# A change to a kernel

A Trainium2 kernel in raw Bass. Each change is traced through the code before it is run; then its result is given, and at the end why.

## The inputs

From the reference program:

~~~python
kernel_name = 'mk_perceiver_d1_seqx_r8_8b3013'
~~~

The reference program's inputs, by name, type and shape:

~~~text
x: float32 [16, 32, 128]
ctx_1024: float32 [16, 512, 128]
mask_1x1xSxS2_fk1: float32 [1, 1, 32, 512]
L0_xattn_wq_w: float32 [128, 128]
L0_xattn_wq_b: float32 [128]
L0_xattn_wk_w: float32 [128, 128]
L0_xattn_wk_b: float32 [128]
L0_xattn_wv_w: float32 [128, 128]
L0_xattn_wv_b: float32 [128]
L0_xattn_wo_w: float32 [128, 128]
L0_xattn_wo_b: float32 [128]
L0_attn_W_in: float32 [512, 128]
L0_attn_conv_w: float32 [256, 1, 4]
L0_attn_conv_b: float32 [256]
L0_attn_Wx: float32 [96, 256]
L0_attn_Wdt: float32 [256, 64]
L0_attn_bdt: float32 [256]
L0_attn_A_log: float32 [256, 16]
L0_attn_D: float32 [256]
L0_attn_conv_w_b: float32 [256, 1, 4]
L0_attn_conv_b_b: float32 [256]
L0_attn_Wx_b: float32 [96, 256]
L0_attn_Wdt_b: float32 [256, 64]
L0_attn_bdt_b: float32 [256]
L0_attn_A_b_log: float32 [256, 16]
L0_attn_D_b: float32 [256]
L0_attn_W_out: float32 [128, 256]
L0_ffn_gate_w: float32 [16, 128]
L0_ffn_ws_in: float32 [128, 128]
L0_ffn_vs_in: float32 [128, 128]
L0_ffn_ws_out: float32 [128, 128]
L0_ffn_e_win: float32 [16, 128, 64]
L0_ffn_e_vin: float32 [16, 128, 64]
L0_ffn_e_wout: float32 [16, 64, 128]
~~~

## The kernel

This version passes the check below. Parts that the changes do not touch are left out, as marked.

~~~python
from contextlib import ExitStack
import concourse.bass as bass
from concourse import mybir
F32 = mybir.dt.float32
F32R = mybir.dt.float32r
BF16 = mybir.dt.bfloat16
ALU = mybir.AluOpType
ACT = mybir.ActivationFunctionType
AX = mybir.AxisListType
P = 128
EPS = 1e-5
NEG_BIG = -1e9
def perceiver_block(nc: bass.Bass, a: dict, out: bass.AP):
    B, S, D = a["x"].shape
    K = a["ctx_1024"].shape[1]
    T = B * S
    TT = T // P
    H = 16
    DH = D // H
    G = 4
    HG = H // G
    KC = K // P
    DI = a["L0_attn_W_in"].shape[0] // 2
    NH = DI // P
    N = a["L0_attn_A_log"].shape[1]
    R = a["L0_attn_Wdt"].shape[1]
    TAPS = a["L0_attn_conv_w"].shape[2]
    PAD = TAPS - 1
    E, _, HE = a["L0_ffn_e_win"].shape
    TOPK = 4
    EP = E * HE // P
    SCALE = float(DH) ** -0.5
    PAIRS = B // 2
    NP = N // 2
    DIRS = 2
    assert T == 512 and D == P and HG * S == P and K == 512 and 2 * N == 32
    with ExitStack() as ctx:
        def sb(name, shape, dt=F32):
            return ctx.enter_context(nc.sbuf_tensor(name, shape, dt))
        def sem(name):
            return ctx.enter_context(nc.semaphore(name))
        duo = [ctx.enter_context(nc.psum_tensor(f"duo{i}", [P, 2, 512], F32)) for i in range(4)]
        bank = [duo[i // 2][:, i % 2, :] for i in range(8)]
# ... lines 44 to 60 left out
        mask_neg = sb("mask_neg", [P, KC, P])
# ... lines 62 to 73 left out
        a_log = sb("a_log", [P, DIRS, NH, N])
        a_exp = sb("a_exp", [P, DIRS, NH, N])
        a_neg = sb("a_neg", [P, DIRS, NH, N])
        d_skip = sb("d_skip", [P, DIRS, NH])
        gate_rows = sb("gate_rows", [E, D])
        gate_w = sb("gate_w", [P, E])
        ws_in = sb("ws_in", [P, P])
        vs_in = sb("vs_in", [P, P])
        ws_out = sb("ws_out", [P, D])
        e_win = sb("e_win", [P, E, HE])
        e_vin = sb("e_vin", [P, E, HE])
        e_wout = sb("e_wout", [P, EP, D])
        x_rows = sb("x_rows", [P, TT, D])
        xb_rows = sb("xb_rows", [P, TT, D])
        x1_rows = sb("x1_rows", [P, TT, D])
        x2_rows = sb("x2_rows", [P, TT, D])
        y_rows = sb("y_rows", [P, TT, D])
        norm_rows = sb("norm_rows", [P, TT, D])
        norm_cols = sb("norm_cols", [P, T])
        stats = sb("stats", [P, TT, 6])
        moments = sb("moments", [P, TT, 2])
# ... lines 95 to 99 left out
        def two(name, shape):
            t = sb(name, [P, 2, *shape])
            return t, [t[:, u] for u in range(2)]
        ctx_rows_all, ctx_rows = two("ctx_rows", [KC, D])
        ctx_cols = sb("ctx_cols", [P, K])
        HALF = P // 2
        k_high = [sb(f"k_high{u}", [P, K], F32R) for u in range(2)]
# ... lines 107 to 127 left out
        dt_low = sb("dt_low", [R, DIRS, T])
        bc_parts = [sb(f"bc_parts{d}", [P, T], BF16) for d in range(DIRS)]
        bc_rest = sb("bc_rest", [P, DIRS, T])
        bc_mid = sb("bc_mid", [P, DIRS, T], BF16)
        feed_all = sb("feed", [P, 2, NH * T])
        state_all = sb("state", [P, 2, NH * T])
        read_all = sb("read", [P, 2, NH * T])
        sp_pos = probs_t_all[:, 0].rearrange("p g c m -> p (g c m)").rearrange("p (d h t) -> p d h t", d=DIRS, h=NH)
        dt_cols = sb("dt_cols", [P, DIRS, NH, T])
        dtu = sb("dtu", [P, DIRS, NH, T])
        w_conv_rows = dt_cols[:, 0, :, :].rearrange("p h (j m) -> p h j m", j=TAPS)
        w_conv = state_all[:, 0, :].rearrange("p (h j m) -> p h j m", h=NH, j=TAPS)
        b_wide = [sb(f"b_wide{u}", [P, T]) for u in range(2)]
        both = lambda t: t.rearrange("p (h t) -> p h t", h=NH)
        feed, state, read = ([t[:, u, :] for u in range(2)] for t in (feed_all, state_all, read_all))
        states = state + [t.rearrange("p u k -> p (u k)") for t in (masked_all, probs_all)]
        flat = lambda t: t.rearrange("p u c d -> p (u c d)")
        sp_abs, sp_exp, sp_ln = ([both(t[:, 1, :]), both(other)] for t, other in (
            (feed_all, flat(ctx_rows_all)), (state_all, flat(v_rows_all)),
            (read_all, probs_t_all[:, 1, 0:2].rearrange("p g c m -> p (g c m)"))))
        gated = probs_t_all[:, 1, 0:2].rearrange("p g c m -> p g (c m)")
        skip_parts = [both(t.rearrange("p u k -> p (u k)")) for t in (masked_all, probs_all)]
        gates = sb("gates", [P, TT, E])
        beats, ties = (t[:, :, :].rearrange("p u k -> p (u k)").rearrange("p (t e f) -> p t e f", t=TT, e=E)
                       for t in (masked_all, probs_all))
        rank = sb("rank", [P, TT, E])
        kept = sb("kept", [P, TT, E])
        kept_sum = sb("kept_sum", [P, TT])
        kept_inv = sb("kept_inv", [P, TT])
        combine = sb("combine", [P, TT, E])
        comb_parts = sb("comb_parts", [P, T], BF16)
        comb_mid = bc_mid[0:E, 0, :]
        comb_rest = bc_rest[0:E, 0, :]
        act_in, v_in = [q_cols, heads_cols], b_wide
        mixed = [t[:, u, h * T:(h + 1) * T] for t in (feed_all, state_all, read_all) for u in range(2) for h in range(NH)]
        hidden = [v_rows_all[:, u].rearrange("p c d -> p (c d)") for u in range(2)]
        x_in, attn_w_in, out_w_in, mask_loaded, mamba_w_in, ffn_w_in = (
            sem(n) for n in ("x_in", "attn_w_in", "out_w_in", "mask_loaded", "mamba_w_in", "ffn_w_in"))
        ctx_in = [sem("ctx_in0"), sem("ctx_in1")]
        out_written = sem("out_written")
        consts_step, ident_built, consts_built, pads_cleared, bo_added = (
            sem(n) for n in ("consts_step", "ident_built", "consts_built", "pads_cleared", "bo_added"))
        picks_spread, groupmask_built, mask_scaled, a_ready = (
            sem(n) for n in ("picks_spread", "groupmask_built", "mask_scaled", "a_ready"))
        dve_step, act_step = sem("dve_step"), sem("act_step")
        ln_moments, ln_rstd, ln_rows, ln_turned, ln_cols = (
            sem(n) for n in ("ln_moments", "ln_rstd", "ln_rows", "ln_turned", "ln_cols"))
        weights_turned, weights_kept = sem("weights_turned"), sem("weights_kept")
        q_projected, q_ready, q_split, q_parts_kept, q_blocked = (
            sem(n) for n in ("q_projected", "q_ready", "q_split", "q_parts_kept", "q_blocked"))
        ctx_turned, ctx_kept, k_projected, k_ready, v_projected, v_ready = (
            sem(n) for n in ("ctx_turned", "ctx_kept", "k_projected", "k_ready", "v_projected", "v_ready"))
        k_low_ready, k_moved = sem("k_low_ready"), [sem("k_moved0"), sem("k_moved1")]
        bv_added = sem("bv_added")
        scores_done, masked_ready, probs_ready, p_turned, pt_even, pt_odd = (
            sem(n) for n in ("scores_done", "masked_ready", "probs_ready", "p_turned", "pt_even", "pt_odd"))
        inv_ready, attended, own_step, heads_ready = (
            sem(n) for n in ("inv_ready", "attended", "own_step", "heads_ready"))
        attn_out, x_done, z_done, z_kept, z_ready = (
            sem(n) for n in ("attn_out", "x_done", "z_done", "z_kept", "z_ready"))
        conv_done, u_ready = ([sem(f"{n}{d}") for d in range(DIRS)] for n in ("conv_done", "u_ready"))
        low_done, dt_low_kept, bc_done, bc_high, bc_rested, bc_middle, bc_split = (
            sem(n) for n in ("low_done", "dt_low_kept", "bc_done", "bc_high", "bc_rested", "bc_middle", "bc_split"))
        dt_raw, abs_ready, exp_ready, ln_ready, pos_ready, dt_ready, dtu_ready = (
            sem(n) for n in ("dt_raw", "abs_ready", "exp_ready", "ln_ready", "pos_ready", "dt_ready", "dtu_ready"))
        sp_summed = [sem(f"sp_summed{d}") for d in range(DIRS)]
        taps_in, conv_turned, conv_kept, conv_step, b_kept = (
            sem(n) for n in ("taps_in", "conv_turned", "conv_kept", "conv_step", "b_kept"))
        b_spread, c_spread, decayed, fed, scanned, was_read, summed, skip_ready = (
            sem(n) for n in ("b_spread", "c_spread", "decayed", "fed", "scanned", "was_read", "summed",
                             "skip_ready"))
        skip_summed = sem("skip_summed")
        halves_done, gated_ready, mamba_out, x2_ready = (
            sem(n) for n in ("halves_done", "gated_ready", "mamba_out", "x2_ready"))
        gate_done, gates_ready, combine_ready, combine_turned, comb_split = (
            sem(n) for n in ("gate_done", "gates_ready", "combine_ready", "combine_turned", "comb_split"))
        h_done, h_act, v_kept, h_mixed, h_ready, comb_spread, h_used, y_ready = (
            sem(n) for n in ("h_done", "h_act", "v_kept", "h_mixed", "h_ready", "comb_spread", "h_used",
                             "y_ready"))
        score_bank, turn_bank, proj_bank, out_bank, v_bank = bank[0:2], bank[2:4], bank[4:6], bank[6], bank[7]
        rows_of = lambda t: t.rearrange("b s d -> (b s) d").rearrange("(t p) d -> p t d", p=P)
        column = lambda v: v.rearrange("(p o) -> p o", o=1)
        halves = lambda v: v.rearrange("(h p) -> p h", p=P)
        MAMBA = [("L0_attn_conv_w", "L0_attn_conv_b", "L0_attn_Wx", "L0_attn_Wdt", "L0_attn_bdt",
# ... lines 212 to 214 left out
        ATTN_LOADS, OUT_LOADS, MAMBA_LOADS, FFN_LOADS = 5, 3, 2 + 8 * DIRS, 7
        block = ctx.enter_context(nc.Block())
        @block.sync
        def _(sp):
            def load_ctx(b, u, late):
                if late:
                    sp.wait_ge(ctx_turned, b - 1)
                src = a["ctx_1024"][bass.ds(b, 1)].rearrange("o (p c) d -> (o p) c d", c=KC)
                sp.dma_start(ctx_rows[u][:, :, :], src).then_inc(ctx_in[u], 16)
# ... lines 224 to 234 left out
            def move_k(b, u):
                sp.wait_ge(k_ready, b + 1)
                sp.dma_start(k_mix[u][HALF:P, 0, :].bitcast(F32), k_high[u][0:HALF, :].bitcast(F32)).then_inc(k_moved[u], 16)
                sp.dma_start(k_mix[u][0:HALF, 1, :].bitcast(F32), k_high[u][HALF:P, :].bitcast(F32)).then_inc(k_moved[u], 16)
            for u in range(2):
                load_ctx(2 + u, u, True)
# ... lines 241 to 245 left out
            sp.dma_start(w_out_rows[:, :], a["L0_attn_W_out"]).then_inc(mamba_w_in, 16)
            for d, (cw, cb, wx, wd, bd, al, ds) in enumerate(MAMBA):
                sp.dma_start(wx_rows[:, d, :], a[wx]).then_inc(mamba_w_in, 16)
                sp.dma_start(wdt_rows[:, d, :, :], a[wd].rearrange("(h p) r -> p h r", p=P)).then_inc(mamba_w_in, 16)
# ... lines 250 to 253 left out
                sp.dma_start(d_skip[:, d, :], halves(a[ds]), allow_slow_non_contiguous=True).then_inc(mamba_w_in, 16)
                sp.dma_start(gate_rows[:, :], a["L0_ffn_gate_w"]).then_inc(mamba_w_in, 16) if d == 0 else \
                    sp.dma_start(ws_out[:, :], a["L0_ffn_ws_out"]).then_inc(mamba_w_in, 16)
            with sp.Fori(2, PAIRS) as i:
                for u in range(2):
                    load_ctx(2 * i + u, u, True)
                    move_k(2 * i - 2 + u, u)
            for u in range(2):
                move_k(B - 2 + u, u)
            sp.dma_start(e_win[:, :, :], a["L0_ffn_e_win"].rearrange("e d h -> d e h")).then_inc(ffn_w_in, 16)
            sp.dma_start(e_vin[:, :, :], a["L0_ffn_e_vin"].rearrange("e d h -> d e h")).then_inc(ffn_w_in, 16)
            sp.dma_start(e_wout[:, :, :], a["L0_ffn_e_wout"].rearrange("(j e) h d -> (e h) j d", j=EP)).then_inc(ffn_w_in, 16)
            sp.dma_start(ws_in[:, :], a["L0_ffn_ws_in"]).then_inc(ffn_w_in, 16)
            sp.dma_start(vs_in[:, :], a["L0_ffn_vs_in"]).then_inc(ffn_w_in, 16)
            sp.wait_ge(y_ready, 1)
            sp.dma_start(rows_of(out), y_rows[:, :, :]).then_inc(out_written, 16)
            sp.wait_ge(out_written, 16)
        @block.gpsimd
        def _(pool):
            built = [0]
            def link(ins):
                built[0] += 1
                ins.then_inc(consts_step, 1)
                pool.wait_ge(consts_step, built[0])
            def where(t, pattern, base, step, compare, fill):
                return nc.gpsimd.affine_select(out=t, in_=t, compare_op=compare, fill=fill, base=base,
                                               pattern=pattern, channel_multiplier=step)
# ... lines 281 to 316 left out
                               bo[:, :].unsqueeze(1).to_broadcast([P, TT, D]), ALU.add).then_inc(bo_added, 1)
            pool.wait_ge(mamba_w_in, 16 * MAMBA_LOADS)
            for h in range(NH):
                pool.tensor_tensor(w_conv_rows[:, h, :, :],
                                   w_in_rows[:, h, :].unsqueeze(1).to_broadcast([P, TAPS, D]),
                                   conv_w[:, 0, h, :].unsqueeze(2).to_broadcast([P, TAPS, D]),
                                   ALU.mult).then_inc(taps_in, 1)
            pool.tensor_copy(pick_bc[:, :, :], pick[:, :].unsqueeze(2).to_broadcast([P, 2 * N, P])).then_inc(picks_spread, 1)
            pool.tensor_copy(pick_ex[:, :, :], pick[:, 0:E].unsqueeze(2).to_broadcast([P, E, HE])).then_inc(picks_spread, 1)
            for d in (1, 0):
                pool.wait_ge(u_ready[d], NH)
                pool.tensor_tensor(skip_parts[d], u_cols[:, d, :, :],
                                   d_skip[:, d, :].unsqueeze(2).to_broadcast([P, NH, T]), ALU.mult).then_inc(skip_ready, 1)
            def sum_softplus(d, halves):
                for h in halves:
                    pool.wait_ge(pos_ready, NH * d + h + 1)
                    pool.wait_ge(ln_ready, NH * d + h + 1)
                    pool.tensor_tensor(sp_pos[:, d, h, :], sp_pos[:, d, h, :], sp_ln[d][:, h, :],
                                       ALU.add).then_inc(sp_summed[d], 1)
            def feed_states(d, k, u, late):
                pool.wait_ge(b_kept, k + 1)
                if late:
                    pool.wait_ge(scanned, k - 1)
                pool.tensor_tensor(both(feed[u]), dtu[:, d, :, :],
                                   b_wide[u][:, :].unsqueeze(1).to_broadcast([P, NH, T]), ALU.mult).then_inc(fed, 1)
            sum_softplus(0, [1])
            pool.wait_ge(bc_middle, 1)
            pool.wait_ge(sp_summed[0], 1)
            pool.tensor_tensor(bc_parts[0][64:96, :], bc_rest[64:96, 0, :], bc_mid[64:96, 0, :],
                               ALU.subtract).then_inc(bc_split, 1)
            for d in range(DIRS):
                pool.wait_ge(dtu_ready, NH * (d + 1))
# ... lines 349 to 361 left out
        def _(pe):
            def keep_warm(to, products):
                for _ in range(products):
                    pe.matmul(to[:, 0:P], ident[:, :], ident[:, :], start=True, stop=True)
            def turn_norm(n):
                to = bank[(2, 1, 5)[n]]
                for t in range(TT):
                    pe.wait_ge(ln_rows, TT * n + t + 1)
                    last = pe.transpose(to[:, t * P:(t + 1) * P], norm_rows[:, t, :], ident[:, :])
                last.then_inc(ln_turned, 1)
            def turn_ctx(b, u, i, late):
                pe.wait_ge(ctx_in[u], 16 * (i + 1))
                if late:
                    pe.wait_ge(ctx_kept, b)
                for c in range(KC):
                    last = pe.transpose(proj_bank[0][:, c * P:(c + 1) * P], ctx_rows[u][:, c, :], ident[:, :])
                last.then_inc(ctx_turned, 1)
            def project_k(b):
                pe.wait_ge(ctx_kept, b + 1)
                pe.wait_ge(k_low_ready, b)
                pe.matmul(proj_bank[1][:, :], wk[:, :], ctx_cols[:, :], start=True, stop=True).then_inc(k_projected, 1)
            def project_v(b, late):
                if late:
                    pe.wait_ge(v_ready, b)
                for c in range(KC):
                    last = pe.matmul(v_bank[:, c * P:(c + 1) * P], ctx_cols[:, c * P:(c + 1) * P],
                                     wv[:, :], start=True, stop=True)
                last.then_inc(v_projected, 1)
            def score(b, u, i, g, late):
                if g == 0:
                    pe.wait_ge(q_blocked, b + 1)
                    pe.wait_ge(k_ready, b + 1)
                    pe.wait_ge(k_low_ready, b + 1)
                    pe.wait_ge(k_moved[u], 32 * (i + 1))
                if late or g >= 2:
                    pe.wait_ge(masked_ready, G * b + g - 1)
                pe.matmul(score_bank[g % 2][:, :], q_block[u][:, g * HG:(g + 1) * HG, :],
                          k_high[u][:, :], start=True, stop=False)
                pe.matmul(score_bank[g % 2][:, :], q_mix[u][:, g * HG:(g + 1) * HG, :],
                          k_mix[u][:, g // 2, :], start=False, stop=True).then_inc(scores_done, 1)
            def turn_p(b, g, late):
                pe.wait_ge(probs_ready, G * b + g + 1)
                if late or g >= 2:
                    pe.wait_ge((pt_even, pt_odd)[g % 2], 2 * b + g // 2)
                for c in range(KC):
                    last = pe.transpose(turn_bank[g % 2][:, c * P:(c + 1) * P],
                                        probs[g % 2][:, c * P:(c + 1) * P], ident[:, :])
                last.then_inc(p_turned, 1)
# ... lines 410 to 422 left out
            def turn_weights():
# ... lines 424 to 427 left out
                W = R + 2 * N
# ... lines 429 to 449 left out
            project_v(0, False)
            pe.wait_ge(ln_cols, 1)
            pe.matmul(bank[3][:, :], wq[:, :], norm_cols[:, :], start=True, stop=True).then_inc(q_projected, 1)
            turn_ctx(1, 1, 0, True)
            project_k(1)
# ... lines 455 to 495 left out
            turn_norm(1)
            pe.wait_ge(ln_cols, 2)
            here = norm_pad[:, :, PAD:PAD + S]
            pe.wait_ge(weights_kept, 4)
# ... lines 500 to 507 left out
            def project_z(h):
                pe.matmul(bank[4 + h], w_in[:, NH + h, :], here, start=True, stop=True).then_inc(z_done, 1)
            def project_u(d):
                pe.wait_ge(u_ready[d], NH)
                for h in range(NH):
                    last = pe.matmul(bank[6 + d][0:R, :], wx_dt[:, d, h, :], u_cols[:, d, h, :],
                                     start=(h == 0), stop=(h == NH - 1))
                last.then_inc(low_done, 1)
                pe.wait_ge(z_kept, d + 1)
                for h in range(NH):
                    last = pe.matmul(bank[4 + d], wx_bc[:, d, h, :, :], u_cols[:, d, h, :],
                                     start=(h == 0), stop=(h == NH - 1))
                last.then_inc(bc_done, 1)
            def project_dt(d):
                pe.wait_ge(dt_low_kept, d + 1)
                for h in range(NH):
                    pe.matmul(bank[2 * d + h], wdt[:, d, h, :], dt_low[:, d, :],
                              start=True, stop=True).then_inc(dt_raw, 1)
# ... lines 526 to 531 left out
            pe.wait_ge(bc_split, 1)
            pe.matmul(bank[4], pick_bc[:, 0, :], bc_parts[0][:, :], start=True, stop=True).then_inc(b_spread, 1)
            project_dt(1)
            def spread_b(d, n, k):
                pe.wait_ge(b_kept, k)
                pe.matmul(bank[4], pick_bc[:, bass.ds(n, 1), :].rearrange("p o m -> p (o m)"),
                          bc_parts[d][:, :], start=True, stop=True).then_inc(b_spread, 1)
            def spread_c(d, n, k):
                pe.wait_ge(was_read, k)
                pe.matmul(bank[5], pick_bc[:, bass.ds(n + N, 1), :].rearrange("p o m -> p (o m)"),
                          bc_parts[d][:, :], start=True, stop=True).then_inc(c_spread, 1)
            def add_up(k, u, stop):
                pe.wait_ge(was_read, k + 1)
                for h in range(NH):
                    last = pe.matmul(bank[6 + h], ident[:, :], read[u][:, h * T:(h + 1) * T],
                                     start=False, stop=stop)
                last.then_inc(summed, 1)
            pe.wait_ge(bc_rested, DIRS)
            pe.matmul(bank[5], pick_bc[:, N, :], bc_parts[0][:, :], start=True, stop=True).then_inc(c_spread, 1)
            spread_b(0, 1, 1)
            pe.wait_ge(skip_ready, DIRS)
            pe.wait_ge(dt_low_kept, DIRS)
            for h in range(NH):
                for d in range(DIRS):
                    last = pe.matmul(bank[6 + h], ident[:, :], skip_parts[d][:, h, :], start=(d == 0), stop=False)
            last.then_inc(skip_summed, 1)
            spread_b(0, 2, 2)
            spread_b(0, 3, 3)
            def unit(k, u, d_b, n_b, d_c, n_c):
                spread_c(d_c, n_c, k + 1)
                if n_b is not None:
                    spread_b(d_b, n_b, k + 4)
                add_up(k, u, False)
# ... lines 565 to 583 left out
            last.then_inc(mamba_out, 1)
            keep_warm(bank[0], 17)
            turn_norm(2)
            pe.wait_ge(ln_cols, 3)
            pe.wait_ge(x2_ready, 1)
            for t in range(TT):
                last = pe.matmul(bank[4][:, t * E:(t + 1) * E], norm_cols[:, t * P:(t + 1) * P], gate_w[:, :],
                                 start=True, stop=True)
            last.then_inc(gate_done, 1)
            pe.wait_ge(ffn_w_in, 16 * (FFN_LOADS - 2))
            def hidden_in(j):
                if j >= 2:
                    pe.wait_ge(h_act, j - 1)
                    pe.wait_ge(v_kept, j - 1)
                win = e_win[:, 2 * j:2 * j + 2, :] if j < EP else ws_in[:, :]
                vin = e_vin[:, 2 * j:2 * j + 2, :] if j < EP else vs_in[:, :]
                pe.matmul(bank[j % 2][:, :], win, norm_cols[:, :], start=True, stop=True)
                pe.matmul(bank[2 + j % 2][:, :], vin, norm_cols[:, :], start=True, stop=True).then_inc(h_done, 1)
            def spread_combine(j):
                if j >= 2:
                    pe.wait_ge(h_ready, j - 1)
                pe.matmul(bank[6 + j % 2][:, :], pick_ex[:, 2 * j:2 * j + 2, :], comb_parts[:, :],
                          start=True, stop=True).then_inc(comb_spread, 1)
            def hidden_out(j, first, stop):
                if j < EP:
                    pe.wait_ge(h_ready, j + 1)
                else:
                    pe.wait_ge(h_mixed, EP + 1)
                w = e_wout[:, j, :] if j < EP else ws_out[:, :]
                left = hidden[j % 2] if j < EP else mixed[EP]
                for t in range(TT):
                    last = pe.matmul(bank[5][:, t * P:(t + 1) * P], left[:, t * P:(t + 1) * P], w,
                                     start=(first and t == 0), stop=stop, skip_group_check=True)
                last.then_inc(h_used, 1)
            for j in range(EP - 1):
                hidden_in(j)
                if j == EP // 2:
# ... lines 621 to 636 left out
        def _(act):
            nc.scalar.preload_act_table_set("natural_log_exp_and_others")
            def inv_std(n):
                act.wait_ge(ln_moments, n + 1)
                act.activation(ln_var[:, :], moments[:, :, 1], ACT.Ln, bias=EPS).then_inc(act_step, 1)
                act.wait_ge(act_step, n + 1)
                act.activation(rstd[:, :], ln_var[:, :], ACT.Exp, scale=-0.5).then_inc(ln_rstd, 1)
            def keep_ctx(b, late):
                act.wait_ge(ctx_turned, b + 1)
                if late:
                    act.wait_ge(v_projected, b)
                act.copy(ctx_cols[:, :], proj_bank[0][:, :]).then_inc(ctx_kept, 1)
            def keep_k(b, u, late):
                act.wait_ge(k_projected, b + 1)
                if late:
                    act.wait_ge(scores_done, G * (b - 1))
                act.activation(k_high[u][:, :], proj_bank[1][:, :], ACT.Identity,
                               bias=bk[:, 0:1]).then_inc(k_ready, 1)
            def keep_v(b, u, late):
                act.wait_ge(v_projected, b + 1)
                if late:
                    act.wait_ge(attended, b - 1)
                act.copy(v_rows[u][:, :, :], v_bank[:, :].rearrange("p (c d) -> p c d", c=KC)).then_inc(v_ready, 1)
            def exponentials(b, u, g, late, first):
                act.wait_ge(masked_ready, G * b + g + 1)
                if late or g >= 2:
                    act.wait_ge(p_turned, G * b + g - 1)
                if late and not first and g == 0:
                    act.wait_ge(inv_ready, b - 1)
                act.activation(probs[g % 2][:, :], masked[g % 2][:, :], ACT.Exp, bias=neg_max[u][:, g:g + 1],
                               scale=-1.0, accum_out=row_sum[u][:, g:g + 1]).then_inc(probs_ready, 1)
            def keep_pt(b, u, g, late):
                act.wait_ge(p_turned, G * b + g + 1)
                if late and g == 0:
                    act.wait_ge(attended, b - 1)
                act.copy(probs_t[u][:, g, :, :], turn_bank[0][:, :].rearrange("p (c m) -> p c m", c=KC)).then_inc(pt_even, 1)
# ... lines 673 to 706 left out
            W = R + 2 * N
# ... lines 708 to 722 left out
            def keep_dt_low(d):
                act.wait_ge(low_done, d + 1)
                act.copy(dt_low[:, d, :], bank[6 + d][0:R, :]).then_inc(dt_low_kept, 1)
            def keep_z(h):
                act.wait_ge(z_done, h + 1)
                act.copy(z_cols[:, h, :], bank[4 + h]).then_inc(z_kept, 1)
            def bc_first_part(d):
                act.wait_ge(bc_done, d + 1)
                act.copy(bc_parts[d][:, :], bank[4 + d]).then_inc(bc_high, 1)
            def bc_second_part(d):
                act.wait_ge(bc_rested, d + 1)
                act.copy(bc_mid[:, d, :], bc_rest[:, d, :])
                act.copy(bc_parts[d][32:64, :], bc_rest[32:64, d, :]).then_inc(bc_middle, 1)
            def absolutes(d):
                for h in range(NH):
                    act.wait_ge(dt_raw, d * NH + h + 1)
                    act.activation(sp_abs[d][:, h, :], bank[2 * d + h], ACT.Abs,
                                   bias=bdt[:, d, h:h + 1]).then_inc(abs_ready, 1)
            def exps_and_logs(d):
                for h in range(NH):
                    act.wait_ge(abs_ready, d * NH + h + 1)
                    act.activation(sp_exp[d][:, h, :], sp_abs[d][:, h, :], ACT.Exp, scale=-1.0).then_inc(exp_ready, 1)
                for h in range(NH):
                    act.wait_ge(exp_ready, d * NH + h + 1)
                    act.activation(sp_ln[d][:, h, :], sp_exp[d][:, h, :], ACT.Ln, bias=1.0).then_inc(ln_ready, 1)
# ... lines 748 to 755 left out
            for h in range(NH):
                for d in (1, 0):
                    act.wait_ge(conv_done[d], h + 1)
                    act.activation(u_cols[:, d, h, :], bank[h] if d == 0 else u_cols[:, d, h, :], ACT.Silu,
                                   bias=conv_b[:, d, h:h + 1]).then_inc(u_ready[d], 1)
            nc.scalar.preload_act_table_set("natural_log_exp_and_others")
            keep_z(0)
            keep_dt_low(0)
            bc_first_part(0)
            absolutes(0)
            exps_and_logs(0)
            bc_second_part(0)
            keep_z(1)
            keep_dt_low(1)
            bc_first_part(1)
            steps_of = lambda t: t.rearrange("p (b s) -> p b s", s=S)
            def no_decay(d, k, u, late):
                if late:
                    act.wait_ge(scanned, k - 1)
                first = 0 if d == 0 else S - 1
                act.copy(duo[u][:, :, :].rearrange("p h (b s) -> p (h b) s", s=S)[:, :, first:first + 1],
                         zeros[:, :].unsqueeze(2)).then_inc(act_step, 1)
            def decays(d, n, k, u, late):
                if late:
                    act.wait_ge(scanned, k - 1)
                steps = slice(1, S) if d == 0 else slice(0, S - 1)
                for h in range(NH):
                    act.wait_ge(dt_ready, NH * d + h + 1)
                    act.activation(steps_of(duo[u][:, h, :])[:, :, steps], steps_of(dt_cols[:, d, h, :])[:, :, steps],
                                   ACT.Exp, scale=a_neg[:, d, h, bass.ds(n, 1)]).then_inc(decayed, 1)
            def keep_b(k, u, late):
                act.wait_ge(b_spread, k + 1)
                if late:
                    act.wait_ge(fed, k - 1)
                act.copy(b_wide[u][:, :], bank[4]).then_inc(b_kept, 1)
            act.wait_ge(a_ready, 1)
            act.wait_ge(pads_cleared, 2)
            act.wait_ge(pos_ready, NH)
            no_decay(0, 0, 0, False)
            keep_b(0, 0, False)
            decays(0, 0, 0, 0, False)
            keep_b(1, 1, False)
            absolutes(1)
            for h in range(NH):
                act.activation(sp_pos[:, 1, h, :], bank[2 + h], ACT.Relu, bias=bdt[:, 1, h:h + 1]).then_inc(pos_ready, 1)
            act.wait_ge(pos_ready, DIRS * NH)
            act.wait_ge(abs_ready, DIRS * NH)
            no_decay(0, 1, 1, False)
            decays(0, 1, 1, 1, False)
            bc_second_part(1)
# ... lines 806 to 832 left out
            for j in range(EP + 1):
                act.wait_ge(h_done, j + 1)
                if j >= 2:
                    act.wait_ge(h_mixed, j - 1)
# ... lines 837 to 839 left out
        def _(dve):
            steps = [0]
            def link(ins):
                steps[0] += 1
                ins.then_inc(dve_step, 1)
                dve.wait_ge(dve_step, steps[0])
            def layer_norm(n, rows):
                if n:
                    dve.wait_ge(ln_turned, n)
                for t in range(TT):
                    last = dve.bn_stats(stats[:, t, :], rows[:, t, :])
                link(last)
                for t in range(TT):
                    last = dve.bn_aggr(moments[:, t, :], stats[:, t, :])
                last.then_inc(ln_moments, 1)
                dve.wait_ge(ln_moments, n + 1)
                link(dve.tensor_scalar(newton[:, 0, :], moments[:, :, 1], EPS, None, ALU.add))
                dve.wait_ge(ln_rstd, n + 1)
                link(dve.tensor_tensor(newton[:, 1, :], rstd[:, :], rstd[:, :], ALU.mult))
                link(dve.tensor_tensor(newton[:, 1, :], newton[:, 1, :], newton[:, 0, :], ALU.mult))
                link(dve.tensor_scalar(newton[:, 1, :], newton[:, 1, :], -0.5, 1.5, ALU.mult, ALU.add))
                link(dve.tensor_tensor(newton[:, 2, :], newton[:, 1, :], rstd[:, :], ALU.mult))
                for t in range(TT):
                    dve.tensor_scalar(norm_rows[:, t, :], rows[:, t, :], moments[:, t, 0:1],
                                      newton[:, 2, t:t + 1], ALU.subtract, ALU.mult).then_inc(ln_rows, 1)
                dve.wait_ge(ln_turned, n + 1)
                if n == 1:
                    dve.wait_ge(pads_cleared, 2)
                to = norm_pad[:, :, PAD:PAD + S] if n == 1 else norm_cols[:, :].rearrange("p (b s) -> p b s", s=S)
                dve.tensor_copy(to, bank[(2, 1, 5)[n]][:, :].rearrange("p (b s) -> p b s", s=S)).then_inc(ln_cols, 1)
            def mask_scores(b, u, g, late):
                dve.wait_ge(scores_done, G * b + g + 1)
                if late or g >= 2:
                    dve.wait_ge(probs_ready, G * b + g - 1)
                dve.memset(turnstile[g][:, :], 0.0)
                dve.tensor_tensor_reduce(masked[g % 2][:, :].rearrange("p (c m) -> p c m", c=KC),
                                         score_bank[g % 2][:, :].rearrange("p (c m) -> p c m", c=KC),
                                         mask_neg[:, :, :], -1.0, 3.0e38, ALU.add, ALU.min,
                                         neg_max[u][:, g:g + 1]).then_inc(masked_ready, 1)
            def keep_k_low(b, u, late):
                dve.wait_ge(k_ready, b + 1)
                if late:
                    dve.wait_ge(scores_done, G * (b - 1))
                for m, rows in enumerate((slice(0, HALF), slice(HALF, P))):
                    last = dve.scalar_tensor_tensor(k_mix[u][rows, m, :], proj_bank[1][rows, :],
                                                    bk[rows, 0:1], k_high[u][rows, :], ALU.add, ALU.subtract)
                last.then_inc(k_low_ready, 1)
            def keep_pt(b, u, g, late):
                dve.wait_ge(p_turned, G * b + g + 1)
                if late and g == 1:
                    dve.wait_ge(attended, b - 1)
                dve.tensor_copy(probs_t[u][:, g, :, :], turn_bank[1][:, :].rearrange("p (c m) -> p c m", c=KC)).then_inc(pt_odd, 1)
            def spread_sums(b, u, late):
                dve.wait_ge(probs_ready, G * b + G)
                if late:
                    dve.wait_ge(attended, b - 1)
                dve.reciprocal(row_inv[u][:, :], row_sum[u][:, :]).then_inc(own_step, 1)
                dve.wait_ge(own_step, 3 * b + 1)
                dve.tensor_copy(row_inv_wide[u][:, :, :],
                                row_inv[u][:, :].unsqueeze(2).to_broadcast([P, G, S])).then_inc(inv_ready, 1)
            def own_heads(b, u):
                dve.wait_ge(attended, b + 1)
                at = lambda lo: out_bank[:, lo:lo + P].rearrange("p (h s) -> p h s", h=HG)
                dve.tensor_tensor(own_inv[:, :, :], at(P),
                                  groupmask[:, :].unsqueeze(2).to_broadcast([P, HG, S]), ALU.mult).then_inc(own_step, 1)
                dve.wait_ge(own_step, 3 * b + 2)
                dve.tensor_tensor(own_out[:, :, :], at(0), own_inv[:, :, :], ALU.mult).then_inc(own_step, 1)
                dve.wait_ge(own_step, 3 * b + 3)
                dve.tensor_reduce(heads_cols[:, bass.ds(b * S, S)], own_out[:, :, :].rearrange("p h s -> p s h"),
                                  AX.X, ALU.add).then_inc(heads_ready, 1)
# ... lines 910 to 960 left out
            for h in range(NH):
# ... lines 962 to 965 left out
                for ahead in range(1, TAPS):
                    dve.wait_ge(conv_step, PAD * h + ahead)
                    so_far = steps_in(u_cols[:, 1, h, :])[:, :, 0:S - ahead]
                    dve.scalar_tensor_tensor(so_far, steps_in(bank[2 + h])[:, :, ahead:S],
                                             conv_w[:, 1, h, PAD - ahead:TAPS - ahead], so_far, ALU.mult,
                                             ALU.add).then_inc(conv_step if ahead < PAD else conv_done[1], 1)
            def bc_remainder(d):
                dve.wait_ge(bc_high, d + 1)
                dve.tensor_tensor(bc_rest[:, d, :], bank[4 + d], bc_parts[d][:, :], ALU.subtract).then_inc(bc_rested, 1)
            def lost_in_logs(d):
                for h in range(NH):
                    dve.wait_ge(exp_ready, d * NH + h + 1)
                    last = dve.tensor_scalar(dt_cols[:, d, h, :], sp_exp[d][:, h, :], 1.0, -1.0, ALU.add, ALU.add)
                link(last)
                for h in range(NH):
                    last = dve.tensor_tensor(dt_cols[:, d, h, :], sp_exp[d][:, h, :], dt_cols[:, d, h, :], ALU.subtract)
                link(last)
            def finish_dt(d):
                if d == 0:
                    dve.wait_ge(ln_ready, 1)
                    link(dve.tensor_tensor(sp_pos[:, 0, 0, :], sp_pos[:, 0, 0, :], sp_ln[0][:, 0, :], ALU.add))
                for h in range(NH):
                    if d == 1 or h == 1:
                        dve.wait_ge(sp_summed[d], h + 1 if d == 1 else 1)
                    dve.tensor_tensor(dt_cols[:, d, h, :], dt_cols[:, d, h, :], sp_pos[:, d, h, :], ALU.add).then_inc(dt_ready, 1)
                for h in range(NH):
                    dve.wait_ge(dt_ready, NH * d + h + 1)
                    dve.tensor_tensor(dtu[:, d, h, :], dt_cols[:, d, h, :], u_cols[:, d, h, :], ALU.mult).then_inc(dtu_ready, 1)
# ... lines 994 to 1002 left out
            def scan(d, k, v, late):
                u = v % 2
                dve.wait_ge(decayed, NH * (k + 1))
                dve.wait_ge(fed, k + 1)
                if late:
                    dve.wait_ge(was_read, k - 3)
                dve.tensor_tensor_scan(ends(states[v], d), ends(duo[u][:, :, :].rearrange("p h t -> p (h t)"), d),
                                       ends(feed[u], d), 0.0, ALU.mult, ALU.add).then_inc(scanned, 1)
            def read_states(k, v, late):
                dve.wait_ge(c_spread, k + 1)
                dve.wait_ge(scanned, k + 1)
                if late:
                    dve.wait_ge(summed, k - 1)
                dve.tensor_tensor(both(read[v % 2]), both(states[v]),
                                  bank[5].unsqueeze(1).to_broadcast([P, NH, T]), ALU.mult).then_inc(was_read, 1)
            def step(d, k, v, scans_late=True, reads_late=True):
                scan(d, k + 1, (v + 1) % 4, scans_late)
                read_states(k, v, reads_late)
# ... lines 1021 to 1024 left out
            dve.tensor_tensor(bc_parts[1][64:96, :], bc_rest[64:96, 1, :], bc_mid[64:96, 1, :],
                              ALU.subtract).then_inc(bc_split, 1)
            lost_in_logs(1)
            finish_dt(1)
            dve.wait_ge(skip_summed, 1)
            for v in range(1, 4):
                step(0, v, v, v == 3, v >= 2)
            for d in range(DIRS):
# ... lines 1033 to 1040 left out
                if d == 0:
                    step(1, N - 1, 3)
                else:
                    read_states(2 * N - 1, 3, True)
            dve.wait_ge(z_ready, NH)
            for h in range(NH):
                dve.wait_ge(halves_done, h + 1)
                last = dve.tensor_tensor(gated[:, h, :], bank[6 + h][:, :], z_act[:, h, :], ALU.mult)
            last.then_inc(gated_ready, 1)
            dve.wait_ge(mamba_out, 1)
            dve.scalar_tensor_tensor(x2_rows[:, :, :], bank[4][:, :].rearrange("p (t d) -> p t d", t=TT), 0.5,
                                     x1_rows[:, :, :], ALU.mult, ALU.add).then_inc(x2_ready, 1)
            dve.wait_ge(x2_ready, 1)
            layer_norm(2, x2_rows)
            dve.wait_ge(gates_ready, 1)
            for t in range(TT):
                mine = gates[:, t, :].unsqueeze(2).to_broadcast([P, E, E])
                other = gates[:, t, :].unsqueeze(1).to_broadcast([P, E, E])
                dve.tensor_tensor(beats[:, t, :, :], other, mine, ALU.is_gt)
                last = dve.tensor_tensor(ties[:, t, :, :], other, mine, ALU.is_equal)
            link(last)
            link(dve.tensor_tensor(ties[:, :, :, :], ties[:, :, :, :],
                                   earlier[:, :, :].unsqueeze(1).to_broadcast([P, TT, E, E]), ALU.mult))
            link(dve.tensor_tensor(beats[:, :, :, :], beats[:, :, :, :], ties[:, :, :, :], ALU.add))
# ... lines 1065 to 1068 left out
            dve.tensor_tensor(combine[:, :, :], kept[:, :, :],
                              kept_inv[:, :].unsqueeze(2).to_broadcast([P, TT, E]), ALU.mult).then_inc(combine_ready, 1)
            link(dve.memset(comb_parts[:, :], 0.0))
            dve.wait_ge(combine_turned, 1)
            link(dve.tensor_copy(comb_parts[0:E, :], bank[4][0:E, :]))
            link(dve.tensor_tensor(comb_rest, bank[4][0:E, :], comb_parts[0:E, :], ALU.subtract))
            link(dve.tensor_copy(comb_mid, comb_rest))
            dve.tensor_copy(comb_parts[32:32 + E, :], comb_mid)
            dve.tensor_tensor(comb_parts[64:64 + E, :], comb_rest, comb_mid, ALU.subtract).then_inc(comb_split, 1)
            for j in range(EP):
                dve.wait_ge(h_mixed, j + 1)
# ... lines 1080 to 1082 left out
                dve.tensor_tensor(hidden[j % 2][:, :], bank[6 + j % 2][:, :], mixed[j], ALU.mult).then_inc(h_ready, 1)
            dve.wait_ge(h_used, EP + 1)
            dve.tensor_tensor(y_rows[:, :, :], bank[5][:, :].rearrange("p (t d) -> p t d", t=TT), x2_rows[:, :, :],
                              ALU.add).then_inc(y_ready, 1)
_INS = ['x', 'ctx_1024', 'mask_1x1xSxS2_fk1', 'L0_xattn_wq_w', 'L0_xattn_wq_b', 'L0_xattn_wk_w', 'L0_xattn_wk_b',
# ... lines 1088 to 1092 left out
def kernel(**inputs):
# ... lines 1094 to 1099 left out
    for name in _INS:
        v = _np.ascontiguousarray(inputs[name])
        arrays[f"in_{name}_dram"] = v
        args[name] = nc.dram_tensor(f"in_{name}_dram", v.shape, _mybir.dt.from_np(v.dtype), kind="ExternalInput").ap()
    out = nc.dram_tensor("out_0_dram", (16, 32, 128), _mybir.dt.float32, kind="ExternalOutput").ap()
# ... lines 1105 to 1108 left out
~~~

## The check

Each version is built for the chip and then run in the instruction-level simulator with its race detector on. The run must end, and the outputs must be finite and agree with the reference within bounds. A version can fail by a data race, a semaphore race, a deadlock, NaN or inf, wrong values, a read of memory that it has not written, or a refusal by the build. The simulator fills memory that was never written with NaN and refuses most reads of bytes that still belong to an earlier tile.

## Change 1, to the kernel above

~~~diff
--- before.py
+++ after.py
@@ -80,8 +80,8 @@
         ws_in = sb("ws_in", [P, P])
         vs_in = sb("vs_in", [P, P])
         ws_out = sb("ws_out", [P, D])
-        e_win = sb("e_win", [P, E, HE])
-        e_vin = sb("e_vin", [P, E, HE])
+        win_parts = sb("win_parts", [P, 2, E * HE + P], F32R)
+        vin_parts = sb("vin_parts", [P, 2, E * HE + P], F32R)
         e_wout = sb("e_wout", [P, EP, D])
         x_rows = sb("x_rows", [P, TT, D])
         xb_rows = sb("xb_rows", [P, TT, D])
@@ -137,7 +137,8 @@
         dtu = sb("dtu", [P, DIRS, NH, T])
         w_conv_rows = dt_cols[:, 0, :, :].rearrange("p h (j m) -> p h j m", j=TAPS)
         w_conv = state_all[:, 0, :].rearrange("p (h j m) -> p h j m", h=NH, j=TAPS)
-        b_wide = [sb(f"b_wide{u}", [P, T]) for u in range(2)]
+        e_win, e_vin = (feed_all[:, u, :].rearrange("p (e f) -> p e f", e=E) for u in range(2))
+        b_wide = [sb("b_wide", [P, T]), mask_neg[:, :, :].rearrange("p c m -> p (c m)")]
         both = lambda t: t.rearrange("p (h t) -> p h t", h=NH)
         feed, state, read = ([t[:, u, :] for u in range(2)] for t in (feed_all, state_all, read_all))
         states = state + [t.rearrange("p u k -> p (u k)") for t in (masked_all, probs_all)]
@@ -147,6 +148,7 @@
             (read_all, probs_t_all[:, 1, 0:2].rearrange("p g c m -> p (g c m)"))))
         gated = probs_t_all[:, 1, 0:2].rearrange("p g c m -> p g (c m)")
         skip_parts = [both(t.rearrange("p u k -> p (u k)")) for t in (masked_all, probs_all)]
+        norm_high, norm_low = k_high
         gates = sb("gates", [P, TT, E])
         beats, ties = (t[:, :, :].rearrange("p u k -> p (u k)").rearrange("p (t e f) -> p t e f", t=TT, e=E)
                        for t in (masked_all, probs_all))
@@ -155,7 +157,7 @@
         kept_sum = sb("kept_sum", [P, TT])
         kept_inv = sb("kept_inv", [P, TT])
         combine = sb("combine", [P, TT, E])
-        comb_parts = sb("comb_parts", [P, T], BF16)
+        comb_parts = bc_parts[0]
         comb_mid = bc_mid[0:E, 0, :]
         comb_rest = bc_rest[0:E, 0, :]
         act_in, v_in = [q_cols, heads_cols], b_wide
@@ -196,7 +198,8 @@
         b_spread, c_spread, decayed, fed, scanned, was_read, summed, skip_ready = (
             sem(n) for n in ("b_spread", "c_spread", "decayed", "fed", "scanned", "was_read", "summed",
                              "skip_ready"))
-        skip_summed = sem("skip_summed")
+        skip_summed, w_high_ready, w_split, norm_split = (
+            sem(n) for n in ("skip_summed", "w_high_ready", "w_split", "norm_split"))
         halves_done, gated_ready, mamba_out, x2_ready = (
             sem(n) for n in ("halves_done", "gated_ready", "mamba_out", "x2_ready"))
         gate_done, gates_ready, combine_ready, combine_turned, comb_split = (
@@ -260,8 +263,8 @@
                     move_k(2 * i - 2 + u, u)
             for u in range(2):
                 move_k(B - 2 + u, u)
-            sp.dma_start(e_win[:, :, :], a["L0_ffn_e_win"].rearrange("e d h -> d e h")).then_inc(ffn_w_in, 16)
-            sp.dma_start(e_vin[:, :, :], a["L0_ffn_e_vin"].rearrange("e d h -> d e h")).then_inc(ffn_w_in, 16)
+            sp.dma_start(e_win, a["L0_ffn_e_win"].rearrange("e d h -> d e h")).then_inc(ffn_w_in, 16)
+            sp.dma_start(e_vin, a["L0_ffn_e_vin"].rearrange("e d h -> d e h")).then_inc(ffn_w_in, 16)
             sp.dma_start(e_wout[:, :, :], a["L0_ffn_e_wout"].rearrange("(j e) h d -> (e h) j d", j=EP)).then_inc(ffn_w_in, 16)
             sp.dma_start(ws_in[:, :], a["L0_ffn_ws_in"]).then_inc(ffn_w_in, 16)
             sp.dma_start(vs_in[:, :], a["L0_ffn_vs_in"]).then_inc(ffn_w_in, 16)
@@ -323,6 +326,14 @@
                                    ALU.mult).then_inc(taps_in, 1)
             pool.tensor_copy(pick_bc[:, :, :], pick[:, :].unsqueeze(2).to_broadcast([P, 2 * N, P])).then_inc(picks_spread, 1)
             pool.tensor_copy(pick_ex[:, :, :], pick[:, 0:E].unsqueeze(2).to_broadcast([P, E, HE])).then_inc(picks_spread, 1)
+            pool.wait_ge(ffn_w_in, 16 * (FFN_LOADS - 2))
+            pieces = [(feed_all[:, u, :], parts, slice(0, E * HE)) for u, parts in enumerate((win_parts, vin_parts))]
+            pieces += [(t[:, :], parts, slice(E * HE, E * HE + P)) for t, parts in ((ws_in, win_parts), (vs_in, vin_parts))]
+            for whole, parts, at in pieces:
+                pool.tensor_copy(parts[:, 0, at], whole).then_inc(w_high_ready, 1)
+            for n, (whole, parts, at) in enumerate(pieces):
+                pool.wait_ge(w_high_ready, n + 1)
+                pool.tensor_tensor(parts[:, 1, at], whole, parts[:, 0, at], ALU.subtract).then_inc(w_split, 1)
             for d in (1, 0):
                 pool.wait_ge(u_ready[d], NH)
                 pool.tensor_tensor(skip_parts[d], u_cols[:, d, :, :],
@@ -590,15 +601,18 @@
                 last = pe.matmul(bank[4][:, t * E:(t + 1) * E], norm_cols[:, t * P:(t + 1) * P], gate_w[:, :],
                                  start=True, stop=True)
             last.then_inc(gate_done, 1)
-            pe.wait_ge(ffn_w_in, 16 * (FFN_LOADS - 2))
+            pe.wait_ge(w_split, 4)
+            pe.wait_ge(norm_split, 2)
             def hidden_in(j):
                 if j >= 2:
                     pe.wait_ge(h_act, j - 1)
                     pe.wait_ge(v_kept, j - 1)
-                win = e_win[:, 2 * j:2 * j + 2, :] if j < EP else ws_in[:, :]
-                vin = e_vin[:, 2 * j:2 * j + 2, :] if j < EP else vs_in[:, :]
-                pe.matmul(bank[j % 2][:, :], win, norm_cols[:, :], start=True, stop=True)
-                pe.matmul(bank[2 + j % 2][:, :], vin, norm_cols[:, :], start=True, stop=True).then_inc(h_done, 1)
+                at = slice(j * P, (j + 1) * P)
+                products = ((0, norm_high), (0, norm_low), (1, norm_high))
+                for to, parts in ((bank[j % 2], win_parts), (bank[2 + j % 2], vin_parts)):
+                    for n, (part, norm_part) in enumerate(products):
+                        last = pe.matmul(to[:, :], parts[:, part, at], norm_part[:, :], start=(n == 0), stop=(n == 2))
+                last.then_inc(h_done, 1)
             def spread_combine(j):
                 if j >= 2:
                     pe.wait_ge(h_ready, j - 1)
@@ -762,12 +776,12 @@
             keep_z(0)
             keep_dt_low(0)
             bc_first_part(0)
+            act.wait_ge(w_split, 4)
             absolutes(0)
             exps_and_logs(0)
             bc_second_part(0)
             keep_z(1)
             keep_dt_low(1)
-            bc_first_part(1)
             steps_of = lambda t: t.rearrange("p (b s) -> p b s", s=S)
             def no_decay(d, k, u, late):
                 if late:
@@ -793,6 +807,7 @@
             act.wait_ge(pos_ready, NH)
             no_decay(0, 0, 0, False)
             keep_b(0, 0, False)
+            bc_first_part(1)
             decays(0, 0, 0, 0, False)
             keep_b(1, 1, False)
             absolutes(1)
@@ -1052,6 +1067,10 @@
                                      x1_rows[:, :, :], ALU.mult, ALU.add).then_inc(x2_ready, 1)
             dve.wait_ge(x2_ready, 1)
             layer_norm(2, x2_rows)
+            dve.wait_ge(ln_cols, 3)
+            dve.tensor_copy(norm_high[:, :], norm_cols[:, :]).then_inc(norm_split, 1)
+            dve.wait_ge(norm_split, 1)
+            dve.tensor_tensor(norm_low[:, :], norm_cols[:, :], norm_high[:, :], ALU.subtract).then_inc(norm_split, 1)
             dve.wait_ge(gates_ready, 1)
             for t in range(TT):
                 mine = gates[:, t, :].unsqueeze(2).to_broadcast([P, E, E])
~~~

### Trace

1. Hunks in order.
- `e_win`, `e_vin` tensors go; `win_parts`, `vin_parts` appear, F32R, [P, 2, E*HE+P].
- `e_win`, `e_vin` become views of `feed_all[:, 0]`, `[:, 1]`; `b_wide[1]` becomes a view of `mask_neg`.
- `norm_high, norm_low = k_high`; `comb_parts = bc_parts[0]`.
- New semaphores `w_high_ready`, `w_split`, `norm_split`.
- SP: the two DMA destinations are the views.
- Pool: a wait on `ffn_w_in`, four copies, four subtractions, before the skip products.
- PE: waits `w_split` 4 and `norm_split` 2; `hidden_in` does three products per output bank.
- ACT: `wait_ge(w_split, 4)` before `absolutes(0)`; `bc_first_part(1)` moves behind `keep_b(0, ...)`.
- DVE: norm split after `layer_norm(2, ...)`.

2. Shapes. `beats` views 1024 elements as (t=4, e, f) and is used with [E, E], so E=16. `2*j:2*j+2` experts filled 128 stationary columns, so HE=64, E*HE=1024, EP=8. `duo[u]`, two banks of 512, feeds a scan with `feed[u]`, so NH=2 and `feed_all[:, u]` holds 1024 elements. The view "(e f)" with e=16 gives f=64, matching "d e h". `parts` has 1152 columns; `at` for j=8 is 1024:1152, the shared piece. All fit.

3. Space. Added: 2 x 2 x 1152 x 4 = 18432 bytes per partition. Removed: 8192 for the experts, 2048 for `b_wide1`, 1024 for `comb_parts`. Net is +7168 bytes. The allocations at lines 44-60, 62-73, 95-99 and 107-127 are left out, so the total cannot be formed. This remains a residual risk.

4. Does the DMA count cover the data that Pool reads? The five SP loads `e_win`, `e_vin`, `e_wout`, `ws_in`, `vs_in` give 80, and the wait is 16*(7-2)=80. That requires every increment of all five, so no partial completion of a shared semaphore can satisfy it. The Trainium skill's DMA page says only the full count means landed data; that holds here.

5. Does `feed_all` have another user while it holds weights? Printed users: `sp_abs[0]` = `feed_all[:, 1]`, written by ACT in `absolutes(0)`; `feed[u]`, written by Pool in `feed_states`; `mixed` in the expert phase. `absolutes(0)` now follows `act.wait_ge(w_split, 4)`, reached only when the last Pool subtraction is complete. `feed_states` waits `b_kept`, which ACT raises after that same wait. `mixed` comes much later. Earlier users in left-out lines are not guessed at. The printed ones are ordered.

6. Pool chain. Copies n=0..3 raise `w_high_ready` to 1..4; subtraction n waits n+1. Subtraction 0 at value 1 needs copy 0, subtraction 3 at 4 needs copy 3. The GPSIMD page's warning about cores concerns reads across partitions of other cores; these operands keep their partitions, and the semaphore is waited anyway. All operands are SBUF, legal for Pool. Every column of both parts 0 and 1 is written before PE's `w_split` 4: 0:1024 from `feed_all`, 1024:1152 from `ws_in`/`vs_in`.

7. Can the new Pool wait close a cycle? SP reaches the five loads after `move_k(B-1)`, needing `k_ready` 16 from attention. Pool's previous work is `bo_added`, `taps_in` and `picks_spread`, all issued before the new wait. Its next items, the skip products, are needed by PE only at `skip_ready`. ACT's wait on `w_split` needs Pool, which needs only SP's loads. SP's printed waits there are `k_ready`, and `ctx_turned` earlier, all attention events. ACT has passed attention when it reaches this wait. No cycle.

8. The moved `bc_first_part(1)`. It reads bank 5 after `bc_done` 2. Now `keep_b(0)` precedes it, which waits `b_spread` 1. PE raises that after `bc_split` 1. Pool raises `bc_split` after `bc_middle` 1 and `sp_summed[0]` 1; those need `bc_second_part(0)`, `ln_ready` 2 and `pos_ready` 2. ACT has issued its parts of these. `pos_ready` for d=0 is raised in left-out lines (994-1002 among them); ACT already waits `pos_ready` NH before `no_decay`. Does anything before `b_spread` 1 need `bc_high` 2? `bc_remainder(1)` does, on DVE. It would bite only if DVE did it before the d=0 positive parts, and its call lies in left-out lines. If it stands before `finish_dt(0)`, the chain still moves, since `b_spread` 1 does not need `dt_ready`.

9. Is bank 5 kept until the late read? PE's next printed write to bank 5 is the first `c_spread`, behind `pe.wait_ge(bc_rested, DIRS)`, which needs DVE's remainder of bank 5, which needs `bc_high` 2. `no_decay(0, 0, 0)` writes `duo[0]`, banks 0 and 1. The first `b_spread` writes bank 4. `project_dt(1)` writes banks 2 and 3. No collision with ACT reading bank 5. Bank 4 is released by `bc_rested` 1 through `bc_middle`, as that chain includes both of its readers.

10. Does `bc_second_part(1)` still follow? It waits `bc_rested` 2 after `decays(0, 1, ...)`. DVE may wait for `decayed` 2 in its first scan; `decays(0, 0, ...)` comes after `bc_first_part(1)`, which needs only `bc_done` 2. PE produced that before its `bc_split` wait or in the partly hidden lines between; `project_dt(1)` follows at once, and `dt_low_kept` 2 is issued by ACT earlier. It progresses.

11. `b_wide[1]` over `mask_neg`, 512 F32. The last printed readers are DVE's `mask_scores`; `masked_ready` is waited by ACT for the last group before its exponentials, so `keep_b(1, 1, ...)` comes later. Writer before first read: `fed` follows `b_kept` 2. In the expert phase both halves of `b_wide` are free scratch as before.

12. `comb_parts` over `bc_parts[0]`. PE's d=0 spreads end before `mamba_out`, which DVE waits before the norm and hence before the memset. The whole tensor is zeroed, then rows 0:16, 32:48, 64:80 are filled, so stale B/C rows do not leak into `pick_ex`. Both are BF16 [P, T].

13. `norm_high`/`norm_low` over `k_high`, K=T=512. Score matmuls and the `k_moved` DMAs precede attention's end; PE waited 32*(i+1) per slot before scoring, so the DMA reads are ordered too. `keep_k_low` is DVE's own and earlier, and PE waits `k_low_ready` before the score matmuls whose `scores_done` DVE waits for. The copy waits `ln_cols` 3, the subtraction waits `norm_split` 1, PE waits 2. No hole.

14. `hidden_in`: high*high starts, high*norm_low adds, weight_low*norm_high stops, per bank, one bank each. Both operands are F32R with 128 columns and 512 moving. The dropped low*low product is second order. `h_done` rises once per j, on the last matmul to bank 2+j%2, and matmuls complete in order as the Trainium skill states. The `h_act` and `v_kept` guards are kept.

15. Weighing. The riskiest new access is ACT's write of `sp_abs[0]` over `e_vin`, closed by `act.wait_ge(w_split, 4)`. Doubts left are the unsummed 7168 bytes and the hidden DVE order around `bc_remainder(1)`. No printed line yields a fault, so a pass is expected.

Verdict before the run: it passes the check (chance of passing: 75 in 100).

### Result

The version passed the check.

## Why change 1 passed

A near version failed with a data race:

~~~text
RaceCondition: Single-core race (core 0)
WRITE(feed) without proper synchronization with prior op READ(feed) which is Pool instruction #78, but this WRITE is only synchronized with Pool instructions through #70.
Prior Instruction I-252 :  PL TensorTensor wait:S[w_high_ready]>=2 out=[dt.float32r@vin_parts_set+1152:[[2304, 128], [1, 1024]]] in=[dt.float32@feed_set+1024:[[2048, 128], [1, 1024]], dt.float32r@vin_parts_set:[[2304, 128], [1, 1024]]] op=AluOpType.subtract  update:S[w_split]++1
[cut]
~~~

From that version to this one:

~~~diff
--- before.py
+++ after.py
@@ -777,4 +777,5 @@
             keep_dt_low(0)
             bc_first_part(0)
+            act.wait_ge(w_split, 4)
             absolutes(0)
             exps_and_logs(0)
~~~

`e_vin` is now `feed_all[:, 1]`, and so is `sp_abs[0]`, by `both(t[:, 1, :])`. The weights land there by DMA. Pool reads them twice: in the copy that makes part 0, and again in `pool.tensor_tensor(parts[:, 1, at], whole, parts[:, 0, at], ALU.subtract)`. ACT's `absolutes(0)` then overwrites the same 1024 elements per partition.

The line that orders them is `act.wait_ge(w_split, 4)`. All four subtractions increment `w_split`, so 4 requires every one to be complete. It stands before the first printed write of `sp_abs[0]`. Pool's `feed_states` also writes `feed`, but only after `b_kept`, which ACT raises later.

The near version lacks only that line. Its message names the earlier access: I-252, waiting `w_high_ready` at 2, reads `feed_set+1024` and writes `vin_parts`. It is the second subtraction, Pool instruction #78, while the write was ordered only through #70. The writing instruction is cut off; it is likely the first activation of `absolutes(0)`.

The deciding rule comes from the message and the code: a write over bytes that another engine reads must wait for that reader's completion. The architecture page says the same of engines, which synchronize only through semaphores. In the kernel before the change `e_vin` had its own tensor, so this overlap did not exist.

On a chip. No chip run of this version is shown, and a pass in the simulator leaves that open.

The trace in hindsight. The forecast was right. Step 5 decided it: it found that `sp_abs[0]` shares `feed_all[:, 1]` with the weights and closed that with the ACT wait, the one line whose absence fails. Step 15 again named this as the riskiest access. Step 3 could not form the space total; the build accepted it. Steps 8 and 10 leaned partly on left-out lines for the order of DVE calls and PE work, and step 4 takes the five printed loads as the only ones that raise `ffn_w_in` by then. The pass settles these for the checker, with no deadlock and no race reported.

To carry over. When a loaded tensor becomes a view of scratch, list every alias of that scratch and check that its next writer waits for the last read of the loaded data, including a second read such as a residual subtraction on another engine.
